# A change to a kernel

A Trainium2 kernel in raw Bass. Each change is traced through the code before it is run; then its result is given, and at the end why.

## The inputs

From the reference program:

~~~python
kernel_name = 'mk_early_fusion_d1_tok_img1024_r4_2d6fa3'
~~~

The reference program's inputs, by name, type and shape:

~~~text
x: float32 [16, 3, 96, 96]
txt: float32 [16, 77, 256]
L0_tok_ln1_g: float32 [768]
L0_tok_ln1_b: float32 [768]
L0_tok_W_proj: float32 [768, 256]
L0_tok_b_proj: float32 [256]
L0_tok_ln2_g: float32 [256]
L0_tok_ln2_b: float32 [256]
L0_tok_cls_token: float32 [1, 1, 256]
L0_tok_pos_emb: float32 [1, 37, 256]
L0_attn_W_dq: float32 [128, 256]
L0_attn_W_uq: float32 [256, 128]
L0_attn_W_dkv: float32 [128, 256]
L0_attn_W_uk: float32 [256, 128]
L0_attn_W_uv: float32 [256, 128]
L0_attn_W_o: float32 [256, 256]
L0_ffn_Wg: float32 [8, 256, 256]
L0_ffn_Wu: float32 [8, 256, 256]
L0_ffn_Wd: float32 [8, 256, 256]
L0_ffn_Wr: float32 [256, 8]
L0_ffn_temperature: float32 [1]
~~~

## The kernel

This version passes the check below. Parts that the changes do not touch are left out, as marked.

~~~python
from contextlib import ExitStack
import concourse.bass as bass
from concourse import mybir
F32 = mybir.dt.float32
F32R = mybir.dt.float32r
BF16 = mybir.dt.bfloat16
I32 = mybir.dt.int32
ALU = mybir.AluOpType
ACT = mybir.ActivationFunctionType
AX = mybir.AxisListType
NI = 16
NPATCH = 36
NTXT = 77
T = 1 + NPATCH + NTXT
C = 256
KT = C // 128
PD = 768
PT = PD // 128
G = NI // 2
GP = 2 * NPATCH
TG = 2 * T
NC = NI // 4
TC = 4 * T
NH = 16
HS = C // NH
L = 128
NPAIR = NH // 2
NE = 8
EW = 6 * C
EPS = 1e-5
MASKED = -3.0e38
RSQRT_SEED = float(0x5F3759DF)
REP = 4
AW = 3 * C + 2 * NPAIR * 128
LEAD = 8
GOLDEN_CENTER = 0.36787944117144233
GOLDEN_LOWER = 0.5 - 0.28768207245178085
GOLDEN_UPPER = 0.5
def settle(eng, past):
    eng.sem_inc(past, 1)
class Steps:
    def __init__(self, eng, sem, start=0):
        self.eng, self.sem, self.start, self.n = eng, sem, start, 0
    def __call__(self, instruction):
        instruction.then_inc(self.sem, 1)
        self.n += 1
    def join(self):
        self.eng.wait_ge(self.sem, self.start + self.n)
    def then(self, instruction):
        self(instruction)
        self.join()
def three_pass(pe, out, whi, wlo, xhi, xlo, first, last):
    pe.matmul(out, whi, xhi, start=first, stop=False)
    pe.matmul(out, wlo, xhi, start=False, stop=False)
    return pe.matmul(out, whi, xlo, start=False, stop=last)
def build(nc, patches, txt, by_column, W_proj, by_row, pos_emb, first_token, attn_weights, expert_weights,
          Wr, temperature, out):
    wscratch = nc.dram_tensor("routing_rows", (NI, NE, T), F32, kind="Internal").ap()
    with ExitStack() as ctx:
        def sb(where, name, shape, dt=F32):
            return where.enter_context(nc.sbuf_tensor(name, shape, dt))
        def sem(name):
            return ctx.enter_context(nc.semaphore(name))
        def psum(name, width):
            return ctx.enter_context(nc.psum_tensor(name, [128, width], F32))
        ring = [psum(f"ring{i}", 1024) for i in range(2)]
        trans = psum("trans", 512)
        proj_a = psum("proj_a", 512)
        proj_b = psum("proj_b", 512)
        psY = psum("psY", 512)
        h = sb(ctx, "h", [T, NI, C])
        wh = sb(ctx, "expert_w_hi", [128, NE * EW], F32R)
        ident = sb(ctx, "ident", [128, 128])
        ident_b = sb(ctx, "ident_b", [128, 128], BF16)
        stats = sb(ctx, "stats", [128, 4, 12])
        mv = sb(ctx, "mv", [128, NI, 2])
        rstd = sb(ctx, "rstd", [128, NI])
        offset = sb(ctx, "offset", [128, NI])
        nt = sb(ctx, "newton", [128, 2, NI])
        early = ExitStack()
        praw = sb(early, "praw", [GP, G, PD])
        z = sb(early, "z", [GP, G, C])
# ... lines 83 to 92 left out
        column = sb(upto_attention, "column", [128, 2 * PT + 6])
        pick = sb(upto_attention, "pick", [128, 4, T], F32R)
        embedding = ExitStack()
        pn = [sb(embedding, f"pn{b}", [GP, PD]) for b in range(2)]
        zs = [sb(embedding, f"zs{b}", [128, PT, GP]) for b in range(2)]
        zT = [sb(embedding, f"zT{b}", [128, PT, GP]) for b in range(2)]
        emb = [sb(embedding, f"emb{b}", [GP, C]) for b in range(2)]
        zn = [sb(embedding, f"zn{b}", [GP, C]) for b in range(2)]
        zg = [sb(embedding, f"zg{b}", [GP, C]) for b in range(2)]
        wproj = sb(embedding, "wproj", [128, PT, C])
        rows = sb(embedding, "rows", [GP, 3, C])
        pos = sb(embedding, "pos", [GP, C])
        posb = sb(embedding, "posb", [GP, C])
        cls = sb(embedding, "cls", [1, 3, C])
        embedding.close()
        attention = ExitStack()
        xn = sb(attention, "xn", [T, 2, C])
        xh = sb(attention, "xh", [128, KT, TG], F32R)
        xl = sb(attention, "xl", [128, KT, TG], F32R)
        cdh = sb(attention, "cdh", [128, 2, TG], F32R)
        cdl = sb(attention, "cdl", [128, 2, TG], F32R)
        stacks = [sb(attention, f"stacks{b}", [128, 2, NPAIR, TG], F32R) for b in range(2)]
        vals = [sb(attention, f"vals{b}", [T, 2, NH, HS + 1]) for b in range(2)]
        probs = [sb(attention, f"probs{b}", [T, 2, 4, T]) for b in range(2)]
        mx = sb(attention, "mx", [T, 128])
        mrow = sb(attention, "mrow", [128, T], F32R)
        mdiag = sb(attention, "mdiag", [128, 4, T], F32R)
# ... lines 120 to 147 left out
        emb_w_in = sem("emb_w_in")
        cls_in = sem("cls_in")
        cls_made = sem("cls_made")
        patch_in = [sem(f"patch_in{i}") for i in range(2)]
        text_in = sem("text_in")
        cls_put = sem("cls_put")
# ... lines 154 to 160 left out
        pn_ready = sem("pn_ready")
        pnT_ps = sem("pnT_ps")
        ln1_ready = sem("ln1_ready")
        descend_set = sem("descend_set")
        zs_ready = sem("zs_ready")
        zT_ready = sem("zT_ready")
        emb_ps = sem("emb_ps")
        z_ready = sem("z_ready")
        zn_ready = sem("zn_ready")
        posb_ready = sem("posb_ready")
        zg_ready = sem("zg_ready")
        emb_ready = sem("emb_ready")
        emb_put = [sem(f"emb_put{b}") for b in range(2)]
        h_stat = sem("h_stat")
        ln_ready = sem("ln_ready")
        sp_past = sem("sp_past")
        pool_past = sem("pool_past")
        act_past = sem("act_past")
        tiles_set = sem("tiles_set")
# ... lines 180 to 212 left out
        ln3_ready = sem("ln3_ready")
# ... lines 214 to 241 left out
        def dkv(w, k):
            return w[:, k * L:(k + 1) * L]
        def dq(w, k):
            return w[:, C + k * L:C + (k + 1) * L]
        def veff(w):
            return w[:, 2 * C:3 * C]
        def repeated(w, which):
            at = 3 * C + which * NPAIR * 128
            return w[:, at:at + NPAIR * 128].rearrange("p (h r d) -> p h r d", r=REP, d=HS)
        def pair_w(w, which, pair):
            at = 3 * C + (which * NPAIR + pair) * 128
            return w[:, at:at + 128]
        def heads_of(x):
            return x.rearrange("p (h d) -> p h d", d=HS).unsqueeze(2).to_broadcast([128, NH, REP, HS])
        raw_dkvT, raw_dqT, raw_uqT, raw_dq, raw_uk, raw_uv = (raw[:, j * C:(j + 1) * C] for j in range(6))
        raw_o = raw[:, 6 * C:8 * C]
        def expert_w(w, e, part, k, m):
            at = e * EW + part * KT * C + k * C + m * 128
            return w[:, at:at + 128]
# ... lines 261 to 265 left out
        def over_groups(eng, body):
            with eng.Fori(0, G // 2 - 1) as i:
                for b in range(2):
                    body(2 * i + b, b, True, True)
            body(G - 2, 0, True, False)
            body(G - 1, 1, False, False)
        def proj_bank(s):
            return (proj_b, proj_a)[s % 2]
        def stacked(b, s):
            return stacks[b][:, s // 4, 2 * (s % 4):2 * (s % 4) + 2, :]
        @block.sync
        def _(sp):
            for led in leading:
                sp.sem_inc(led, LEAD)
            for i in range(2):
                sp.dma_start(praw[:, 4 * i:4 * i + 4, :],
                             patches[4 * i:4 * i + 4].rearrange("g p d -> p g d")).then_inc(patch_in[i], 16)
            for dst, src in ((wproj[:, :, :], W_proj.rearrange("(k p) n -> p k n", p=128)),
                             (column[:, :], by_column),
                             (rows[:, :, :].rearrange("p a c -> p (a c)"), by_row.partition_broadcast(GP)),
                             (pos[0:NPATCH, :], pos_emb[0, 1:, :]),
                             (pos[NPATCH:GP, :], pos_emb[0, 1:, :])):
                sp.dma_start(dst, src).then_inc(emb_w_in, 16)
            sp.dma_start(raw[:, :], attn_weights).then_inc(attw_in, 16)
            sp.dma_start(cls[0:1, 0:2, :].rearrange("p a c -> p (a c)"), first_token).then_inc(cls_in, 16)
            for i in range(4):
                sp.dma_start(h[1 + NPATCH:T, 4 * i:4 * i + 4, :],
                             txt[4 * i:4 * i + 4].rearrange("b t c -> t b c")).then_inc(text_in, 16)
            sp.wait_ge(cls_made, 1)
            sp.dma_start(h[0:1, :, :], cls[0:1, 2:3, :].to_broadcast([1, NI, C])).then_inc(cls_put, 16)
            with sp.Fori(0, G // 2) as i:
                for b in range(2):
                    sp.wait_ge(emb_ready, LEAD + 2 * i + b + 1)
                    settle(sp, sp_past)
                    for m in range(2):
                        sp.dma_start(h[1:1 + NPATCH, bass.ds(4 * i + 2 * b + m, 1), :],
                                     emb[b][m * NPATCH:(m + 1) * NPATCH, :].unsqueeze(1)
                                     ).then_inc(emb_put[b], 16)
            with sp.Fori(0, NE) as e:
                sp.wait_ge(wl_ready, LEAD + e)
                settle(sp, sp_past)
                sp.dma_start(stage[:, :].unsqueeze(1), expert_weights[:, bass.ds(e, 1), :]).then_inc(stage_in, 16)
            sp.wait_ge(y_added, LEAD + NI)
            sp.wait_ge(wl_ready, LEAD + NE)
            sp.dma_start(wr_raw[:, :, :], Wr.rearrange("(k p) n -> p k n", p=128)).then_inc(wr_in, 16)
            sp.dma_start(temp[:, 0:1], temperature.partition_broadcast(128)).then_inc(wr_in, 16)
            sp.wait_ge(wT_ready, 1)
            sp.dma_start(wscratch.rearrange("i e t -> (i e) t"), wT[:, :]).then_inc(wT_out, 16)
            sp.wait_ge(wT_out, 16)
            with sp.Fori(0, NC) as c:
                for e in range(NE):
                    if e >= 2:
                        sp.wait_ge(wb_ready, LEAD + NE * c + e - 1)
                        settle(sp, sp_past)
                    else:
                        sp.wait_ge(wb_ready, LEAD + NE * c)
                        settle(sp, sp_past)
                    sp.dma_start(wrow[e % 2][0:1, :].rearrange("p (i t) -> p i t", t=T),
                                 wscratch.rearrange("(c i) e t -> e c i t", i=4)[e, bass.ds(c, 1), :, :]
                                 ).then_inc(wrow_in[e % 2], 16)
                sp.wait_ge(res_ready, LEAD + 2 * c + 2)
                settle(sp, sp_past)
                sp.dma_start(out.rearrange("(c i) t n -> t c i n", i=4)[:, bass.ds(c, 1), :, :],
                             res[:, :, :].unsqueeze(1)).then_inc(out_sent, 16)
            sp.wait_ge(out_sent, LEAD + 16 * NC)
        @block.gpsimd
        def _(pool):
# ... lines 333 to 368 left out
            def group(g, b, ahead, further):
                pool.wait_ge(wh_ready, g + 1)
                settle(pool, pool_past)
                pool.tensor_tensor(wl[:, bass.ds(g * EW, EW)], stage[:, :],
                                   wh[:, bass.ds(g * EW, EW)].bitcast(F32), ALU.subtract).then_inc(wl_ready, 1)
                for m in range(2):
                    pool.wait_ge(y_done, LEAD + 2 * g + m + 1)
                    settle(pool, pool_past)
                    row = h[:, bass.ds(2 * g + m, 1), :].rearrange("p a c -> p (a c)")
                    pool.tensor_tensor(row, row, y[:, m, :], ALU.add).then_inc(y_added, 1)
# ... lines 379 to 381 left out
            with pool.Fori(0, NC) as c:
                for e in range(NE):
# ... lines 384 to 391 left out
                    for m in range(2):
# ... lines 393 to 396 left out
                        else:
                            pool.wait_ge(hl_ready, LEAD + 2 * n)
                        pool.tensor_tensor(hf[m][:, :], sg[m][:, :], wu[m][:, :], ALU.mult).then_inc(hf_ready, 1)
        @block.scalar
        def _(act):
            def norm(dst, src, at):
                w = src.shape[0]
                at = bass.ds(at, 1)
                return act.activation(dst, src[:, at, :].rearrange("p a c -> p (a c)"), ACT.Identity,
                                      scale=rstd[0:w, at], bias=offset[0:w, at])
# ... lines 407 to 409 left out
            act.wait_ge(aT_ps, 1)
            act.mul(aT[:, :, :].rearrange("p k n -> p (k n)"), ring[0][:, 0:512], HS ** -0.5).then_inc(aT_ready, 1)
            act.wait_ge(kv_ps, 1)
            act.copy(repeated(attw_h, 1), heads_of(ring[0][:, 512:512 + C])).then_inc(attw_hi, 1)
            act.copy(veff(attw_h), ring[0][:, 512 + C:1024]).then_inc(attw_hi, 1)
            act.wait_ge(ln1_ready, 1)
            with act.Fori(0, G // 2) as i:
                for b in range(2):
                    act.wait_ge(pnT_ps, LEAD + 2 * i)
                    settle(act, act_past)
                    norm(pn[b][:, :], praw, 2 * i + b).then_inc(pn_ready, 1)
            act.wait_ge(ln_ready, 1)
            def normalised(g):
                act.wait_ge(xt_ps, LEAD + g)
                settle(act, act_past)
                for m in range(2):
                    norm(xn[:, m, :], h, 2 * g + m).then_inc(xn_ready, 1)
            def high_x(g):
                act.wait_ge(xt_ps, LEAD + g + 1)
                act.wait_ge(cd_ps, LEAD + g)
                act.copy(xh[:, :, :], trans[:, 0:2 * TG].rearrange("p (k t) -> p k t", k=KT)).then_inc(xh_ready, 1)
            def high_latents(g):
                act.wait_ge(cd_ps, LEAD + g + 1)
                act.wait_ge(v_ps, LEAD + g)
                act.copy(cdh[:, :, :], proj_a[:, 0:2 * TG].rearrange("p (k t) -> p k t", k=2)).then_inc(cdh_ready, 1)
            def high_qk(g, b, s):
                act.wait_ge(qk_ps, 8 * g + s + 1)
                if s == 0:
                    act.wait_ge(st_ps, LEAD + 4 * (g - 1))
                act.copy(stacked(b, s), proj_bank(s)[:, 0:2 * TG].rearrange("p (k t) -> p k t", k=2)).then_inc(qkh_ready, 1)
            def values_out(g, b):
                act.wait_ge(v_ps, LEAD + g + 1)
                act.wait_ge(pv_done, LEAD + 4 * (g - 1))
                act.copy(vals[b][:, :, :, 0:HS], proj_b[0:T, 0:2 * C].rearrange("p (m h d) -> p m h d", m=2, h=NH)).then_inc(v_ready, 1)
            def high_maxima(g):
                act.wait_ge(m_ps, LEAD + g + 1)
                act.wait_ge(mdiag_ready, LEAD + g)
                act.copy(mrow[:, :], trans[:, 0:T]).then_inc(mh_ready, 1)
            def exponentials(g, u):
                act.wait_ge(st_ps, LEAD + 4 * g + u + 1)
                act.wait_ge(pv_done, LEAD + 4 * g + u - 1)
                act.activation(probs[u % 2][:, :, :, :].rearrange("k a j q -> k a (j q)"),
                               ring[u % 2][0:T, :].rearrange("p (a x) -> p a x", a=2)[:, :, 0:4 * T],
                               ACT.Exp).then_inc(exp_done, 1)
            def group(g, b, ahead, further):
# ... lines 455 to 478 left out
                settle(act, act_past)
                act.copy(wh[:, bass.ds(g * EW, EW)], stage[:, :]).then_inc(wh_ready, 1)
            normalised(0)
            high_x(0)
# ... lines 483 to 486 left out
            values_out(0, 0)
            high_x(1)
            high_latents(1)
            high_qk(1, 1, 0)
            over_groups(act, group)
            act.wait_ge(wr_in, 32)
            act.wait_ge(wr_cleared, 2)
            act.copy(wrh[:, :, 0:NE], wr_raw[:, :, :]).then_inc(wrh_ready, 1)
            act.wait_ge(ln3_ready, 1)
            def x2_norm(g, b):
                act.wait_ge(x2t_ps, LEAD + g - 1)
                settle(act, act_past)
                for m in range(2):
                    norm(x2n[b][:, m, :], h, 2 * g + m).then_inc(x2n_ready, 1)
            def x2_high(g, b):
                act.wait_ge(x2t_ps, LEAD + g + 1)
                settle(act, act_past)
                act.copy(x2h[:, :, bass.ds(g * TG, TG)],
                         (trans, proj_a)[b][:, 0:2 * TG].rearrange("p (k t) -> p k t", k=KT)).then_inc(x2h_ready, 1)
            x2_norm(0, 0)
            with act.Fori(0, G // 2 - 1) as i:
# ... lines 508 to 526 left out
            with act.Fori(0, NC) as c:
# ... lines 528 to 538 left out
                act.wait_ge(o_ps, LEAD + c)
                act.copy(oT[:, 0, :], trans[:, 0:TC]).then_inc(oT_ready0, 1)
        @block.vector
        def _(dve):
            step = Steps(dve, dve_step)
            def moments(images, src, width, parts):
                for j, at in enumerate(images):
                    for q in range(parts):
                        step(dve.bn_stats(stats[0:width, j, 6 * q:6 * q + 6], src(j, q)))
                step.join()
                for j, at in enumerate(images):
                    step(dve.bn_aggr(mv[0:width, at, :].rearrange("p a c -> p (a c)") if not isinstance(at, int) else mv[0:width, at, :],
                                     stats[0:width, j, 0:6 * parts]))
            def rsqrt(width, n):
                v, yy, t = nt[0:width, 0, 0:n], rstd[0:width, 0:n], nt[0:width, 1, 0:n]
                step.join()
                step.then(dve.tensor_scalar(v, mv[0:width, 0:n, 1:2].rearrange("p a c -> p (a c)"), EPS, None, ALU.add))
                step.then(dve.tensor_scalar(yy.bitcast(I32), v.bitcast(I32), -0.5, RSQRT_SEED, ALU.mult, ALU.add))
                for _ in range(3):
                    step.then(dve.tensor_tensor(t, yy, yy, ALU.mult))
                    step.then(dve.scalar_tensor_tensor(t, t, -0.5, v, ALU.mult, ALU.mult))
                    step.then(dve.scalar_tensor_tensor(yy, t, 1.5, yy, ALU.add, ALU.mult))
                step.then(dve.scalar_tensor_tensor(offset[0:width, 0:n], mv[0:width, 0:n, 0:1].rearrange("p a c -> p (a c)"),
                                                   -1.0, yy, ALU.mult, ALU.mult))
            dve.wait_ge(cls_in, 16)
            dve.tensor_tensor(cls[0:1, 2, :], cls[0:1, 0, :], cls[0:1, 1, :], ALU.add).then_inc(cls_made, 1)
            for i in range(2):
                dve.wait_ge(patch_in[i], 16)
                if i:
                    step.join()
                moments(range(4 * i, 4 * i + 4),
                        lambda j, q: praw[:, 4 * i + j, q * (PD // 2):(q + 1) * (PD // 2)], GP, 2)
            rsqrt(GP, G)
            dve.sem_inc(ln1_ready, 1)
            dve.wait_ge(attw_hi, 2)
            dve.tensor_tensor(repeated(attw_l, 1), heads_of(ring[0][:, 512:512 + C]), repeated(attw_h, 1).bitcast(F32),
                              ALU.subtract).then_inc(attw_ready, 1)
            dve.tensor_tensor(veff(attw_l), ring[0][:, 512 + C:1024], veff(attw_h).bitcast(F32),
                              ALU.subtract).then_inc(attw_ready, 1)
            dve.wait_ge(emb_w_in, 16 * 5)
            def patch_affine(g, b):
                dve.wait_ge(pnT_ps, LEAD + g + 1)
                dve.wait_ge(emb_ps, LEAD + g - 1)
                dve.tensor_tensor(zs[b][:, :, :], (trans, proj_a)[b][:, 0:PT * GP].rearrange("p (k t) -> p k t", k=PT),
                                  column[:, 0:PT].unsqueeze(2).to_broadcast([128, PT, GP]), ALU.mult).then_inc(zs_ready, 1)
                dve.wait_ge(zs_ready, LEAD + g + 1)
                dve.tensor_tensor(zT[b][:, :, :], zs[b][:, :, :],
                                  column[:, PT:2 * PT].unsqueeze(2).to_broadcast([128, PT, GP]), ALU.add).then_inc(zT_ready, 1)
            def embedded(g, b):
                dve.wait_ge(emb_ps, LEAD + g + 1)
                at = slice(g, g + 1) if isinstance(g, int) else bass.ds(g, 1)
                dve.tensor_tensor(z[:, at, :].rearrange("p a c -> p (a c)"), (proj_b, psY)[b][0:GP, 0:C], rows[:, 0, :],
                                  ALU.add).then_inc(z_ready, 1)
            patch_affine(0, 0)
            with dve.Fori(0, G // 2 - 1) as i:
                patch_affine(2 * i + 1, 1)
                embedded(2 * i, 0)
                patch_affine(2 * i + 2, 0)
                embedded(2 * i + 1, 1)
            patch_affine(G - 1, 1)
            embedded(G - 2, 0)
            embedded(G - 1, 1)
            dve.wait_ge(z_ready, LEAD + G)
            for i in range(2):
                step.join()
                moments(range(4 * i, 4 * i + 4), lambda j, q: z[:, 4 * i + j, :], GP, 1)
            rsqrt(GP, G)
            with dve.Fori(0, G // 2) as i:
                for b in range(2):
                    at = bass.ds(2 * i + b, 1)
                    dve.tensor_scalar(zn[b][:, :], z[:, at, :].rearrange("p a c -> p (a c)"),
                                      mv[0:GP, at, 0:1].rearrange("p a c -> p (a c)"), rstd[0:GP, at],
                                      ALU.subtract, ALU.mult).then_inc(zn_ready, 1)
                    dve.wait_ge(zn_ready, 2 * i + b + 1)
                    dve.wait_ge(emb_ready, LEAD + 2 * i)
                    dve.tensor_tensor(zg[b][:, :], zn[b][:, :], rows[:, 1, :], ALU.mult).then_inc(zg_ready, 1)
            for b in range(2):
                dve.wait_ge(emb_put[b], LEAD + 32 * (G // 2))
            dve.wait_ge(text_in, 64)
            dve.wait_ge(cls_put, 16)
            for i in range(4):
                step.join()
                moments(range(4 * i, 4 * i + 4), lambda j, q: h[:, 4 * i + j, :], T, 1)
            rsqrt(T, NI)
            for b in range(2):
                dve.memset(vals[b][:, :, :, HS:HS + 1], 1.0).then_inc(tiles_set, 1)
            dve.memset(mx[:, :], 0.0).then_inc(tiles_set, 1)
            dve.wait_ge(tiles_set, 3)
            dve.sem_inc(ln_ready, 1)
            def low_x(g):
                dve.wait_ge(xh_ready, g + 1)
                dve.tensor_tensor(xl[:, :, :], trans[:, 0:2 * TG].rearrange("p (k t) -> p k t", k=KT),
                                  xh[:, :, :].bitcast(F32), ALU.subtract).then_inc(xl_ready, 1)
            def low_latents(g):
                dve.wait_ge(cdh_ready, g + 1)
                dve.tensor_tensor(cdl[:, :, :], proj_a[:, 0:2 * TG].rearrange("p (k t) -> p k t", k=2),
                                  cdh[:, :, :].bitcast(F32), ALU.subtract).then_inc(cdl_ready, 1)
            def low_qk(g, b, s):
                dve.wait_ge(qkh_ready, 8 * g + s + 1)
                at = 2 * PT + s // 4
                dve.scalar_tensor_tensor(stacked(b, s), stacked(b, s).bitcast(F32), column[:, at:at + 1],
                                         proj_bank(s)[:, 0:2 * TG].rearrange("p (k t) -> p k t", k=2),
                                         ALU.mult, ALU.add).then_inc(qkl_ready, 1)
            def maximum(g, u):
                m, half = u // 2, u % 2
                if u == 0:
                    dve.wait_ge(m_ps, LEAD + g)
                dve.wait_ge(s_ps, 4 * g + u + 1)
                dve.tensor_reduce(
                    mx[:, :].rearrange("p (a x) -> p a x", a=2)[:, :, NPAIR * m + 4 * half:NPAIR * m + 4 * half + 4],
                    ring[u % 2][0:T, :].rearrange("p (a x) -> p a x", a=2)[:, :, 0:4 * T]
                    .rearrange("p a (j k) -> p a j k", j=4), AX.X, ALU.max).then_inc(max_done, 1)
            def low_maxima(g):
                dve.wait_ge(mh_ready, g + 1)
                for at in (0, 64):
                    dve.tensor_tensor(mrow[at + 32:at + 64, :], trans[at:at + 32, 0:T],
                                      mrow[at:at + 32, :].bitcast(F32), ALU.subtract).then_inc(ml_ready, 1)
                dve.wait_ge(ml_ready, LEAD + 2 * g + 2)
                dve.wait_ge(st_ps, LEAD + 4 * g)
                dve.tensor_tensor(mdiag[:, :, :], mrow[:, :].bitcast(F32).unsqueeze(1).to_broadcast([128, 4, T]),
                                  column[:, 2 * PT + 2:2 * PT + 6].unsqueeze(2).to_broadcast([128, 4, T]),
                                  ALU.mult).then_inc(mdiag_ready, 1)
            def divide(g, m):
                dve.wait_ge(pv_done, LEAD + 4 * g + 2 * m + 2)
                heads = psY[0:T, 0:NH * (HS + 1)].rearrange("p (h d) -> p h d", h=NH)
                dve.reciprocal(rden[:, m, :], heads[:, :, HS:HS + 1].rearrange("p h d -> p (h d)")).then_inc(rden_ready, 1)
                dve.wait_ge(rden_ready, 2 * g + m + 1)
                dve.wait_ge(y_added, LEAD + 2 * g + m - 1)
                dve.tensor_tensor(y[:, m, :].rearrange("p (h d) -> p h d", h=NH), heads[:, :, 0:HS],
                                  rden[:, m, :].unsqueeze(2).to_broadcast([T, NH, HS]), ALU.mult).then_inc(y_done, 1)
# ... lines 669 to 689 left out
                low_qk(0, 0, s)
            low_x(1)
            low_latents(1)
            maximum(0, 0)
            low_qk(1, 1, 0)
            over_groups(dve, group)
            dve.wait_ge(y_added, LEAD + NI)
            for i in range(4):
                step.join()
                moments(range(4 * i, 4 * i + 4), lambda j, q: h[:, 4 * i + j, :], T, 1)
            rsqrt(T, NI)
            dve.sem_inc(ln3_ready, 1)
            dve.memset(wrh[:, :, :].bitcast(F32), 0.0).then_inc(wr_cleared, 1)
            dve.memset(wrl[:, :, :].bitcast(F32), 0.0).then_inc(wr_cleared, 1)
            dve.wait_ge(wr_cleared, 2)
            dve.wait_ge(wrh_ready, 1)
            dve.tensor_tensor(wrl[:, :, 0:NE], wr_raw[:, :, :], wrh[:, :, 0:NE].bitcast(F32), ALU.subtract).then_inc(wr_ready, 1)
            with dve.Fori(0, G // 2) as i:
                for b in range(2):
                    dve.wait_ge(x2h_ready, 2 * i + b + 1)
                    at = bass.ds((2 * i + b) * TG, TG)
                    dve.tensor_tensor(x2l[:, :, at], (trans, proj_a)[b][:, 0:2 * TG].rearrange("p (k t) -> p k t", k=KT),
                                      x2h[:, :, at].bitcast(F32), ALU.subtract).then_inc(x2l_ready, 1)
            step.then(dve.reciprocal(temp[:, 1:2], temp[:, 0:1]))
            def grid(k):
                return rt[:, k, :]
            def by_image(k):
                return rt[:, k, :].rearrange("p (i e) -> p i e", e=NE)
            def spread(k):
                return rs[:, k, :].unsqueeze(2).to_broadcast([T, NI, NE])
            dve.wait_ge(lg_ps, NC)
            dve.tensor_scalar(grid(0), psY[0:T, 0:NI * NE], temp[0:T, 1:2], None, ALU.mult).then_inc(lg_ready, 1)
            dve.wait_ge(route_exp, 1)
            step.then(dve.tensor_scalar(grid(1), grid(1), 1.0, None, ALU.add))
# ... lines 724 to 744 left out
            def normalise(k):
                step.then(dve.tensor_reduce(rs[:, 3, :], by_image(k), AX.X, ALU.add))
                step.then(dve.tensor_scalar(rs[:, 3, :], rs[:, 3, :], 1e-8, None, ALU.max))
                step.then(dve.reciprocal(rs[:, 3, :], rs[:, 3, :]))
                return dve.tensor_tensor(by_image(k), by_image(k), spread(3), ALU.mult)
# ... lines 750 to 754 left out
            with dve.Fori(0, NC) as c:
# ... lines 756 to 766 left out
                dve.wait_ge(o_ps, LEAD + c)
                dve.tensor_copy(oT[:, 1, :], proj_a[:, 0:TC]).then_inc(oT_ready1, 1)
                dve.wait_ge(o_ps, LEAD + c + 1)
                dve.wait_ge(out_sent, LEAD + 16 * c)
                for half, ps in enumerate((proj_b, psY)):
                    dve.tensor_tensor(res[:, 2 * half:2 * half + 2, :], h[:, bass.ds(4 * c + 2 * half, 2), :],
                                      ps[0:T, :].rearrange("p (i n) -> p i n", i=2), ALU.add).then_inc(res_ready, 1)
        @block.tensor
        def _(pe):
# ... lines 776 to 784 left out
            last.then_inc(kv_ps, 1)
            pe.wait_ge(ident_ready, 4)
            pe.wait_ge(emb_w_in, 16 * 5)
            def patch_transposes(g, b):
                pe.wait_ge(pn_ready, g + 1)
                pe.wait_ge(zs_ready, LEAD + g - 1)
                for k in range(PT):
                    last = pe.transpose((trans, proj_a)[b][:, k * GP:(k + 1) * GP], pn[b][:, k * 128:(k + 1) * 128],
                                        ident[0:GP, 0:GP])
                last.then_inc(pnT_ps, 1)
            def embed(g, b):
                pe.wait_ge(zT_ready, g + 1)
                pe.wait_ge(z_ready, LEAD + g - 1)
                for k in range(PT):
                    last = pe.matmul((proj_b, psY)[b][0:GP, 0:C], zT[b][:, k, :], wproj[:, k, :],
                                     start=(k == 0), stop=(k == PT - 1))
                last.then_inc(emb_ps, 1)
            patch_transposes(0, 0)
            with pe.Fori(0, G // 2 - 1) as i:
                patch_transposes(2 * i + 1, 1)
                embed(2 * i, 0)
                patch_transposes(2 * i + 2, 0)
                embed(2 * i + 1, 1)
            patch_transposes(G - 1, 1)
            embed(G - 2, 0)
            embed(G - 1, 1)
            pe.wait_ge(attw_ready, 4)
            pe.wait_ge(pick_ready, 8)
            def tokens_transposed(g):
                pe.wait_ge(xn_ready, 2 * g + 2)
                pe.wait_ge(ml_ready, LEAD + 2 * (g - 1))
                for m in range(2):
                    for k in range(KT):
                        last = pe.transpose(trans[:, k * TG + m * T:k * TG + (m + 1) * T],
                                            xn[:, m, k * 128:(k + 1) * 128], ident[0:T, 0:T])
                last.then_inc(xt_ps, 1)
            def latents(g, j):
                if j == 0:
                    pe.wait_ge(xh_ready, g + 1)
                    pe.wait_ge(xl_ready, g + 1)
                    pe.wait_ge(qkl_ready, LEAD + 8 * g)
                w = (dkv, dq)[j]
                for k in range(KT):
                    last = three_pass(pe, proj_a[:, j * TG:(j + 1) * TG], w(attw_h, k), w(attw_l, k),
                                      xh[:, k, :], xl[:, k, :], k == 0, k == KT - 1)
                if j == 1:
                    last.then_inc(cd_ps, 1)
# ... lines 832 to 845 left out
            def project_v(g):
                pe.wait_ge(qkl_ready, LEAD + 8 * g + 7)
                for m in range(2):
                    ch, cl = cdh[:, 0, m * T:(m + 1) * T], cdl[:, 0, m * T:(m + 1) * T]
                    o = proj_b[0:T, m * C:(m + 1) * C]
                    pe.matmul(o, ch, veff(attw_h), start=True, stop=False)
                    pe.matmul(o, ch, veff(attw_l), start=False, stop=False)
                    last = pe.matmul(o, cl, veff(attw_h), start=False, stop=True)
                last.then_inc(v_ps, 1)
# ... lines 855 to 875 left out
            def scores(g, b, u):
                if u == 0:
                    pe.wait_ge(qkl_ready, LEAD + 8 * g + 8)
                if u < 2:
                    pe.wait_ge(exp_done, LEAD + 4 * g + u - 1)
                else:
                    pe.wait_ge(max_done, 4 * g + u - 1)
                score(g, b, u, True).then_inc(s_ps, 1)
            def maxima_transposed(g, ahead):
                pe.wait_ge(max_done, 4 * g + 4)
                if ahead:
                    pe.wait_ge(xl_ready, g + 2)
                pe.transpose(trans[:, 0:T], mx[:, :], ident[0:T, 0:T]).then_inc(m_ps, 1)
            def transposed_scores(g, b, u):
                if u >= 2:
                    pe.wait_ge(exp_done, LEAD + 4 * g + u - 1)
                score(g, b, u, False).then_inc(st_ps, 1)
            def weighted(g, b, u, part):
                m, half = u // 2, u % 2
                if part == 0:
                    pe.wait_ge(exp_done, LEAD + 4 * g + u + 1)
                    if u == 0:
                        pe.wait_ge(v_ready, LEAD + g + 1)
                    if half == 0:
                        pe.wait_ge(y_done, LEAD + 2 * g + m)
                for j in range(2 * part, 2 * part + 2):
                    for par in range(2):
                        head = 2 * (4 * half + j) + par
                        last = pe.matmul(psY[0:T, head * (HS + 1):(head + 1) * (HS + 1)], probs[u % 2][:, par, j, :],
                                         vals[b][:, m, head, :], start=True, stop=True)
                if part == 1:
                    last.then_inc(pv_done, 1)
# ... lines 908 to 981 left out
            def gate_up(c, e):
                n = NE * c + e
                at = slice(c * TC, (c + 1) * TC) if isinstance(c, int) else bass.ds(c * TC, TC)
                for m in range(2):
                    pe.wait_ge(sg_ready, LEAD + (2 * n + m - 1 if e else 2 * n))
                    pe.wait_ge(wu_ready, LEAD + (2 * n + m - 1 if e else 2 * n))
                    for part in range(2):
                        for k in range(KT):
                            last = three_pass(pe, ring[m][:, part * 512:part * 512 + TC], expert_w(wh, e, part, k, m),
                                              expert_w(wl, e, part, k, m), x2h[:, k, at], x2l[:, k, at],
                                              k == 0, k == KT - 1)
                    last.then_inc(gu_ps, 1)
# ... lines 994 to 1028 left out
def kernel(x, txt, L0_tok_ln1_g, L0_tok_ln1_b, L0_tok_W_proj, L0_tok_b_proj, L0_tok_ln2_g, L0_tok_ln2_b,
# ... lines 1030 to 1035 left out
    def tiles(w):
        w = np.asarray(w)
        return w.reshape(-1, 128, w.shape[1]).transpose(1, 0, 2).reshape(128, -1)
# ... lines 1039 to 1045 left out
        "by_column": np.concatenate([tiles(np.asarray(v).reshape(PD, 1)) for v in (L0_tok_ln1_g, L0_tok_ln1_b)] + [low, place], 1),
# ... lines 1047 to 1057 left out
    for name, a in laid_out.items():
        a = np.ascontiguousarray(a)
        arrays[f"in_{name}"] = a
        args.append(nc.dram_tensor(f"in_{name}", a.shape, mybir.dt.from_np(a.dtype), kind="ExternalInput").ap())
    out = nc.dram_tensor("out_tokens", (NI, T, C), F32, kind="ExternalOutput").ap()
# ... lines 1063 to 1066 left out
~~~

## The check

Each version is built for the chip and then run in the instruction-level simulator with its race detector on. The run must end, and the outputs must be finite and agree with the reference within bounds. A version can fail by a data race, a semaphore race, a deadlock, NaN or inf, wrong values, a read of memory that it has not written, or a refusal by the build. The simulator fills memory that was never written with NaN and refuses most reads of bytes that still belong to an earlier tile. The race detector takes semaphore waits and drains, with what follows from them, as order. Queue order serves between TensorE's matmuls and transposes, except in the row-tile case below; on another engine it does not order a compute instruction's write after an earlier compute instruction's read, whatever the distance. It also counts as data races, when nothing orders them, two engines on one PSUM bank and 32-partition quadrant, reads included; two matmuls from different row tiles of one tiling mode into one bank and quadrant; and two Pool instructions in which different Q7 cores both read or both write the same 16 partitions, the cores being counted from each operand's start partition. A wait on an engine's compute instruction covers its earlier compute instructions. Most reads of SBUF or PSUM bytes last written under another tensor's name are refused, padding included.

## Change 1, to the kernel above

~~~diff
--- before.py
+++ after.py
@@ -73,10 +73,10 @@
         ident = sb(ctx, "ident", [128, 128])
         ident_b = sb(ctx, "ident_b", [128, 128], BF16)
         stats = sb(ctx, "stats", [128, 4, 12])
-        mv = sb(ctx, "mv", [128, NI, 2])
-        rstd = sb(ctx, "rstd", [128, NI])
-        offset = sb(ctx, "offset", [128, NI])
-        nt = sb(ctx, "newton", [128, 2, NI])
+        mv = sb(ctx, "mv", [128, NI + G, 2])
+        rstd = sb(ctx, "rstd", [128, NI + G])
+        offset = sb(ctx, "offset", [128, NI + G])
+        nt = sb(ctx, "newton", [128, 2, NI + G])
         early = ExitStack()
         praw = sb(early, "praw", [GP, G, PD])
         z = sb(early, "z", [GP, G, C])
@@ -93,17 +93,17 @@
         column = sb(upto_attention, "column", [128, 2 * PT + 6])
         pick = sb(upto_attention, "pick", [128, 4, T], F32R)
         embedding = ExitStack()
-        pn = [sb(embedding, f"pn{b}", [GP, PD]) for b in range(2)]
+        pn = [sb(embedding, f"pn{b}", [GP, PD]) for b in range(4)]
         zs = [sb(embedding, f"zs{b}", [128, PT, GP]) for b in range(2)]
         zT = [sb(embedding, f"zT{b}", [128, PT, GP]) for b in range(2)]
+        wproj = sb(embedding, "wproj", [128, PT, C])
+        cls = sb(embedding, "cls", [1, 3, C])
+        pos = sb(embedding, "pos", [GP, C])
         emb = [sb(embedding, f"emb{b}", [GP, C]) for b in range(2)]
         zn = [sb(embedding, f"zn{b}", [GP, C]) for b in range(2)]
         zg = [sb(embedding, f"zg{b}", [GP, C]) for b in range(2)]
-        wproj = sb(embedding, "wproj", [128, PT, C])
         rows = sb(embedding, "rows", [GP, 3, C])
-        pos = sb(embedding, "pos", [GP, C])
         posb = sb(embedding, "posb", [GP, C])
-        cls = sb(embedding, "cls", [1, 3, C])
         embedding.close()
         attention = ExitStack()
         xn = sb(attention, "xn", [T, 2, C])
@@ -112,8 +112,8 @@
         cdh = sb(attention, "cdh", [128, 2, TG], F32R)
         cdl = sb(attention, "cdl", [128, 2, TG], F32R)
         stacks = [sb(attention, f"stacks{b}", [128, 2, NPAIR, TG], F32R) for b in range(2)]
+        probs = [sb(attention, f"probs{b}", [T, 2, 4, T]) for b in range(2)]
         vals = [sb(attention, f"vals{b}", [T, 2, NH, HS + 1]) for b in range(2)]
-        probs = [sb(attention, f"probs{b}", [T, 2, 4, T]) for b in range(2)]
         mx = sb(attention, "mx", [T, 128])
         mrow = sb(attention, "mrow", [128, T], F32R)
         mdiag = sb(attention, "mdiag", [128, 4, T], F32R)
@@ -277,20 +277,21 @@
         def _(sp):
             for led in leading:
                 sp.sem_inc(led, LEAD)
-            for i in range(2):
+            def patches_in(i):
                 sp.dma_start(praw[:, 4 * i:4 * i + 4, :],
                              patches[4 * i:4 * i + 4].rearrange("g p d -> p g d")).then_inc(patch_in[i], 16)
-            for dst, src in ((wproj[:, :, :], W_proj.rearrange("(k p) n -> p k n", p=128)),
-                             (column[:, :], by_column),
-                             (rows[:, :, :].rearrange("p a c -> p (a c)"), by_row.partition_broadcast(GP)),
-                             (pos[0:NPATCH, :], pos_emb[0, 1:, :]),
-                             (pos[NPATCH:GP, :], pos_emb[0, 1:, :])):
-                sp.dma_start(dst, src).then_inc(emb_w_in, 16)
+            patches_in(0)
             sp.dma_start(raw[:, :], attn_weights).then_inc(attw_in, 16)
+            sp.dma_start(column[:, :], by_column).then_inc(emb_w_in, 16)
+            sp.dma_start(wproj[:, :, :], W_proj.rearrange("(k p) n -> p k n", p=128)).then_inc(emb_w_in, 16)
+            patches_in(1)
+            sp.dma_start(rows[:, :, :].rearrange("p a c -> p (a c)"), by_row.partition_broadcast(GP)).then_inc(emb_w_in, 16)
+            sp.dma_start(pos[0:NPATCH, :], pos_emb[0, 1:, :]).then_inc(emb_w_in, 16)
+            sp.dma_start(pos[NPATCH:GP, :], pos_emb[0, 1:, :]).then_inc(emb_w_in, 16)
             sp.dma_start(cls[0:1, 0:2, :].rearrange("p a c -> p (a c)"), first_token).then_inc(cls_in, 16)
-            for i in range(4):
-                sp.dma_start(h[1 + NPATCH:T, 4 * i:4 * i + 4, :],
-                             txt[4 * i:4 * i + 4].rearrange("b t c -> t b c")).then_inc(text_in, 16)
+            for i in range(2):
+                sp.dma_start(h[1 + NPATCH:T, 8 * i:8 * i + 8, :],
+                             txt[8 * i:8 * i + 8].rearrange("b t c -> t b c")).then_inc(text_in, 16)
             sp.wait_ge(cls_made, 1)
             sp.dma_start(h[0:1, :, :], cls[0:1, 2:3, :].to_broadcast([1, NI, C])).then_inc(cls_put, 16)
             with sp.Fori(0, G // 2) as i:
@@ -412,13 +413,14 @@
             act.wait_ge(kv_ps, 1)
             act.copy(repeated(attw_h, 1), heads_of(ring[0][:, 512:512 + C])).then_inc(attw_hi, 1)
             act.copy(veff(attw_h), ring[0][:, 512 + C:1024]).then_inc(attw_hi, 1)
-            act.wait_ge(ln1_ready, 1)
-            with act.Fori(0, G // 2) as i:
-                for b in range(2):
-                    act.wait_ge(pnT_ps, LEAD + 2 * i)
-                    settle(act, act_past)
-                    norm(pn[b][:, :], praw, 2 * i + b).then_inc(pn_ready, 1)
+            for half in range(2):
+                act.wait_ge(ln1_ready, half + 1)
+                for b in range(4):
+                    act.wait_ge(pnT_ps, LEAD + 4 * half + b - 3)
+                    norm(pn[b][:, :], praw, 4 * half + b).then_inc(pn_ready, 1)
             act.wait_ge(ln_ready, 1)
+            act.wait_ge(pnT_ps, LEAD + G)
+            act.wait_ge(emb_ps, LEAD + G)
             def normalised(g):
                 act.wait_ge(xt_ps, LEAD + g)
                 settle(act, act_past)
@@ -487,12 +489,13 @@
             values_out(0, 0)
             high_x(1)
             high_latents(1)
+            act.wait_ge(ln_ready, 2)
             high_qk(1, 1, 0)
             over_groups(act, group)
             act.wait_ge(wr_in, 32)
             act.wait_ge(wr_cleared, 2)
             act.copy(wrh[:, :, 0:NE], wr_raw[:, :, :]).then_inc(wrh_ready, 1)
-            act.wait_ge(ln3_ready, 1)
+            act.wait_ge(ln3_ready, 2)
             def x2_norm(g, b):
                 act.wait_ge(x2t_ps, LEAD + g - 1)
                 settle(act, act_past)
@@ -549,33 +552,40 @@
                 for j, at in enumerate(images):
                     step(dve.bn_aggr(mv[0:width, at, :].rearrange("p a c -> p (a c)") if not isinstance(at, int) else mv[0:width, at, :],
                                      stats[0:width, j, 0:6 * parts]))
-            def rsqrt(width, n):
-                v, yy, t = nt[0:width, 0, 0:n], rstd[0:width, 0:n], nt[0:width, 1, 0:n]
+            def rsqrt(width, first, n):
+                at = slice(first, first + n)
+                v, yy, t = nt[0:width, 0, at], rstd[0:width, at], nt[0:width, 1, at]
                 step.join()
-                step.then(dve.tensor_scalar(v, mv[0:width, 0:n, 1:2].rearrange("p a c -> p (a c)"), EPS, None, ALU.add))
+                step.then(dve.tensor_scalar(v, mv[0:width, at, 1:2].rearrange("p a c -> p (a c)"), EPS, None, ALU.add))
                 step.then(dve.tensor_scalar(yy.bitcast(I32), v.bitcast(I32), -0.5, RSQRT_SEED, ALU.mult, ALU.add))
                 for _ in range(3):
                     step.then(dve.tensor_tensor(t, yy, yy, ALU.mult))
                     step.then(dve.scalar_tensor_tensor(t, t, -0.5, v, ALU.mult, ALU.mult))
                     step.then(dve.scalar_tensor_tensor(yy, t, 1.5, yy, ALU.add, ALU.mult))
-                step.then(dve.scalar_tensor_tensor(offset[0:width, 0:n], mv[0:width, 0:n, 0:1].rearrange("p a c -> p (a c)"),
+                step.then(dve.scalar_tensor_tensor(offset[0:width, at], mv[0:width, at, 0:1].rearrange("p a c -> p (a c)"),
                                                    -1.0, yy, ALU.mult, ALU.mult))
-            dve.wait_ge(cls_in, 16)
-            dve.tensor_tensor(cls[0:1, 2, :], cls[0:1, 0, :], cls[0:1, 1, :], ALU.add).then_inc(cls_made, 1)
+            def token_moments(half, ready):
+                for i in (2 * half, 2 * half + 1):
+                    step.join()
+                    moments(range(4 * i, 4 * i + 4), lambda j, q: h[:, 4 * i + j, :], T, 1)
+                rsqrt(T, 8 * half, 8)
+                dve.sem_inc(ready, 1)
             for i in range(2):
                 dve.wait_ge(patch_in[i], 16)
                 if i:
                     step.join()
                 moments(range(4 * i, 4 * i + 4),
                         lambda j, q: praw[:, 4 * i + j, q * (PD // 2):(q + 1) * (PD // 2)], GP, 2)
-            rsqrt(GP, G)
-            dve.sem_inc(ln1_ready, 1)
+                rsqrt(GP, 4 * i, 4)
+                dve.sem_inc(ln1_ready, 1)
             dve.wait_ge(attw_hi, 2)
             dve.tensor_tensor(repeated(attw_l, 1), heads_of(ring[0][:, 512:512 + C]), repeated(attw_h, 1).bitcast(F32),
                               ALU.subtract).then_inc(attw_ready, 1)
             dve.tensor_tensor(veff(attw_l), ring[0][:, 512 + C:1024], veff(attw_h).bitcast(F32),
                               ALU.subtract).then_inc(attw_ready, 1)
             dve.wait_ge(emb_w_in, 16 * 5)
+            dve.wait_ge(cls_in, 16)
+            dve.tensor_tensor(cls[0:1, 2, :], cls[0:1, 0, :], cls[0:1, 1, :], ALU.add).then_inc(cls_made, 1)
             def patch_affine(g, b):
                 dve.wait_ge(pnT_ps, LEAD + g + 1)
                 dve.wait_ge(emb_ps, LEAD + g - 1)
@@ -589,42 +599,38 @@
                 at = slice(g, g + 1) if isinstance(g, int) else bass.ds(g, 1)
                 dve.tensor_tensor(z[:, at, :].rearrange("p a c -> p (a c)"), (proj_b, psY)[b][0:GP, 0:C], rows[:, 0, :],
                                   ALU.add).then_inc(z_ready, 1)
-            patch_affine(0, 0)
-            with dve.Fori(0, G // 2 - 1) as i:
-                patch_affine(2 * i + 1, 1)
-                embedded(2 * i, 0)
-                patch_affine(2 * i + 2, 0)
-                embedded(2 * i + 1, 1)
-            patch_affine(G - 1, 1)
-            embedded(G - 2, 0)
+            def second_norm(half):
+                dve.wait_ge(z_ready, LEAD + 4 * half + 4)
+                step.join()
+                moments(range(NI + 4 * half, NI + 4 * half + 4), lambda j, q: z[:, 4 * half + j, :], GP, 1)
+                rsqrt(GP, NI + 4 * half, 4)
+                with dve.Fori(2 * half, 2 * half + 2) as i:
+                    for b in range(2):
+                        at = bass.ds(2 * i + b, 1)
+                        dve.tensor_scalar(zn[b][:, :], z[:, at, :].rearrange("p a c -> p (a c)"),
+                                          mv[0:GP, NI:, :][:, at, 0:1].rearrange("p a c -> p (a c)"), rstd[0:GP, NI:][:, at],
+                                          ALU.subtract, ALU.mult).then_inc(zn_ready, 1)
+                        dve.wait_ge(zn_ready, 2 * i + b + 1)
+                        dve.wait_ge(emb_ready, LEAD + 2 * i + b - 1)
+                        dve.tensor_tensor(zg[b][:, :], zn[b][:, :], rows[:, 1, :], ALU.mult).then_inc(zg_ready, 1)
+            for half in range(2):
+                patch_affine(4 * half, 0)
+                for g in range(4 * half + 1, 4 * half + 4):
+                    patch_affine(g, g % 2)
+                    if g == 5:
+                        second_norm(0)
+                    embedded(g - 1, (g - 1) % 2)
+                if half == 0:
+                    embedded(3, 1)
+            dve.wait_ge(text_in, 32)
+            dve.wait_ge(cls_put, 16)
+            dve.wait_ge(pn_ready, G)
+            for b in range(2):
+                dve.wait_ge(emb_put[b], LEAD + 64)
+            token_moments(0, ln_ready)
             embedded(G - 1, 1)
-            dve.wait_ge(z_ready, LEAD + G)
-            for i in range(2):
-                step.join()
-                moments(range(4 * i, 4 * i + 4), lambda j, q: z[:, 4 * i + j, :], GP, 1)
-            rsqrt(GP, G)
-            with dve.Fori(0, G // 2) as i:
-                for b in range(2):
-                    at = bass.ds(2 * i + b, 1)
-                    dve.tensor_scalar(zn[b][:, :], z[:, at, :].rearrange("p a c -> p (a c)"),
-                                      mv[0:GP, at, 0:1].rearrange("p a c -> p (a c)"), rstd[0:GP, at],
-                                      ALU.subtract, ALU.mult).then_inc(zn_ready, 1)
-                    dve.wait_ge(zn_ready, 2 * i + b + 1)
-                    dve.wait_ge(emb_ready, LEAD + 2 * i)
-                    dve.tensor_tensor(zg[b][:, :], zn[b][:, :], rows[:, 1, :], ALU.mult).then_inc(zg_ready, 1)
-            for b in range(2):
-                dve.wait_ge(emb_put[b], LEAD + 32 * (G // 2))
-            dve.wait_ge(text_in, 64)
-            dve.wait_ge(cls_put, 16)
-            for i in range(4):
-                step.join()
-                moments(range(4 * i, 4 * i + 4), lambda j, q: h[:, 4 * i + j, :], T, 1)
-            rsqrt(T, NI)
-            for b in range(2):
-                dve.memset(vals[b][:, :, :, HS:HS + 1], 1.0).then_inc(tiles_set, 1)
-            dve.memset(mx[:, :], 0.0).then_inc(tiles_set, 1)
-            dve.wait_ge(tiles_set, 3)
-            dve.sem_inc(ln_ready, 1)
+            second_norm(1)
+            dve.wait_ge(emb_ps, LEAD + G)
             def low_x(g):
                 dve.wait_ge(xh_ready, g + 1)
                 dve.tensor_tensor(xl[:, :, :], trans[:, 0:2 * TG].rearrange("p (k t) -> p k t", k=KT),
@@ -690,15 +696,19 @@
                 low_qk(0, 0, s)
             low_x(1)
             low_latents(1)
+            for b in range(2):
+                dve.wait_ge(emb_put[b], LEAD + 128)
+            token_moments(1, ln_ready)
+            for b in range(2):
+                dve.memset(vals[b][:, :, :, HS:HS + 1], 1.0).then_inc(tiles_set, 1)
+            dve.memset(mx[:, :], 0.0).then_inc(tiles_set, 1)
+            dve.wait_ge(tiles_set, 3)
             maximum(0, 0)
             low_qk(1, 1, 0)
             over_groups(dve, group)
             dve.wait_ge(y_added, LEAD + NI)
-            for i in range(4):
-                step.join()
-                moments(range(4 * i, 4 * i + 4), lambda j, q: h[:, 4 * i + j, :], T, 1)
-            rsqrt(T, NI)
-            dve.sem_inc(ln3_ready, 1)
+            token_moments(0, ln3_ready)
+            token_moments(1, ln3_ready)
             dve.memset(wrh[:, :, :].bitcast(F32), 0.0).then_inc(wr_cleared, 1)
             dve.memset(wrl[:, :, :].bitcast(F32), 0.0).then_inc(wr_cleared, 1)
             dve.wait_ge(wr_cleared, 2)
@@ -785,30 +795,28 @@
             last.then_inc(kv_ps, 1)
             pe.wait_ge(ident_ready, 4)
             pe.wait_ge(emb_w_in, 16 * 5)
-            def patch_transposes(g, b):
+            def patch_transposes(g, k):
                 pe.wait_ge(pn_ready, g + 1)
                 pe.wait_ge(zs_ready, LEAD + g - 1)
-                for k in range(PT):
-                    last = pe.transpose((trans, proj_a)[b][:, k * GP:(k + 1) * GP], pn[b][:, k * 128:(k + 1) * 128],
+                for n in range(PT):
+                    last = pe.transpose((trans, proj_a)[k % 2][:, n * GP:(n + 1) * GP], pn[k][:, n * 128:(n + 1) * 128],
                                         ident[0:GP, 0:GP])
                 last.then_inc(pnT_ps, 1)
-            def embed(g, b):
+            def embed(g, k):
                 pe.wait_ge(zT_ready, g + 1)
                 pe.wait_ge(z_ready, LEAD + g - 1)
-                for k in range(PT):
-                    last = pe.matmul((proj_b, psY)[b][0:GP, 0:C], zT[b][:, k, :], wproj[:, k, :],
-                                     start=(k == 0), stop=(k == PT - 1))
+                for n in range(PT):
+                    last = pe.matmul((proj_b, psY)[k % 2][0:GP, 0:C], zT[k % 2][:, n, :], wproj[:, n, :],
+                                     start=(n == 0), stop=(n == PT - 1))
                 last.then_inc(emb_ps, 1)
-            patch_transposes(0, 0)
-            with pe.Fori(0, G // 2 - 1) as i:
-                patch_transposes(2 * i + 1, 1)
-                embed(2 * i, 0)
-                patch_transposes(2 * i + 2, 0)
-                embed(2 * i + 1, 1)
-            patch_transposes(G - 1, 1)
-            embed(G - 2, 0)
-            embed(G - 1, 1)
+            with pe.Fori(0, 2) as i:
+                patch_transposes(4 * i, 0)
+                for k in range(1, 4):
+                    patch_transposes(4 * i + k, k)
+                    embed(4 * i + k - 1, k - 1)
+                embed(4 * i + 3, 3)
             pe.wait_ge(attw_ready, 4)
+            pe.wait_ge(z_ready, LEAD + G)
             pe.wait_ge(pick_ready, 8)
             def tokens_transposed(g):
                 pe.wait_ge(xn_ready, 2 * g + 2)
@@ -893,6 +901,7 @@
             def weighted(g, b, u, part):
                 m, half = u // 2, u % 2
                 if part == 0:
+                    pe.wait_ge(tiles_set, 3)
                     pe.wait_ge(exp_done, LEAD + 4 * g + u + 1)
                     if u == 0:
                         pe.wait_ge(v_ready, LEAD + g + 1)
~~~

### Trace

1. Hunks, in order.
- `mv`, `rstd`, `offset`, `nt` grow from NI=16 to NI+G=24 columns.
- `pn` goes from 2 to 4 buffers; `wproj`, `cls`, `pos` move ahead of `emb`.
- `probs` moves ahead of `vals`.
- SP: input DMAs reordered; text in two DMAs of 8 images.
- ACT: patch norms become static in two halves, pn[0..3]; waits on `pnT_ps`, `emb_ps`, and `ln_ready` 2 and `ln3_ready` 2 are added.
- DVE: `rsqrt(width, first, n)`, `token_moments`, `second_norm`; `cls` add moved later; embedding order rewritten; `vals`/`mx` memsets moved after `low_latents(1)`.
- PE: one `Fori(0, 2)` of four groups; waits on `z_ready` and `tiles_set` added.

2. Space and layout. Both stacks open at one base.
Embedding bytes: pn 0–12288, zs –15744, zT –19200, wproj –25344, cls –28416, pos –29440, emb –31488, zn –33536, zg –35584, rows –38656, posb –39680.
Attention bytes: xn 0–2048, xh –3872, xl –5696, cdh –7520, cdl –9344, stacks0 –23936, stacks1 –38528, probs0 –42176, probs1 –45824, vals –50176, then mx.
Embedding stays the smaller, so the extra pn costs nothing. The four statistics tensors add 64+32+32+64 = 192 bytes. The total cannot be formed because some allocations are left out.

3. SP waits. `emb_w_in` still receives five increments and its printed waiters want 80, so order is immaterial. `text_in` receives 2*16=32 and DVE waits for 32. Images 0–7 and 8–15 are covered. SP stops at `cls_made` 1. Does the later `cls` add form a cycle? DVE first needs `patch_in`, `attw_hi`, `emb_w_in`, `cls_in`, all fed by DMAs issued before that SP wait. No cycle.

4. ACT patch norms. For g=4*half+b the wait is `LEAD + g - 3`. g=0..3 pass on the lead; g=4 wants one transpose group, the one that read pn[0]; g=7 wants four, and group 3 read pn[3]. Exact. `ln1_ready` is incremented after rsqrt columns 0–3, then 4–7; its last step is joined. Integer `bass.ds` is already exercised by `normalised(0)`.

5. PE against DVE. PE: T0 T1 E0 T2 E1 T3 E2 E3, T4 T5 E4 T6 E5 T7 E6 E7. DVE: A0 A1 D0 A2 D1 A3 D2 D3, A4 A5 N0 D4 A6 D5 A7 D6, tokens, D7, N1.
First: T2 wants zs count 1 (A0); A2 wants E0. Middle: E3 wants A3 and z count 2 (D1); D3 wants E3; A4 wants T4 and E2; E5 wants A5 and D3. Last: A7 wants T7 and E5; E7 wants A7 and z count 6 (D5), issued before the token block. Every need is met earlier, so no cycle.
Banks: trans/proj_a follow k%2, which equals g%2; `zs_ready` LEAD+g-1 closes group g-2's read. proj_b/psY: `z_ready` LEAD+g-1 closes D(g-2). The zs rewrite at g follows the wait after zs(g-1), which covers zT(g-2)'s earlier read.

6. `second_norm`. z[0..3] are complete through `z_ready` LEAD+4, z[4..7] through LEAD+8. Loop trips are i=0,1 then 2,3; `zn_ready` targets run 1..8 without a gap. Does the rewrite of zg[b] outrun Pool? At g the wait is emb_ready >= LEAD+g-1, meaning groups 0..g-2 have finished. At g=2 that is one, the user of zg[0]; at g=7 six, through group 5. zn[b] rewritten at g was read by zg(g-2); the wait after zn(g-1) covers it.
`mv[0:GP, NI:, :][:, at, 0:1]` gives columns 16–23, where `moments(range(NI + 4*half, ...))` and `rsqrt(GP, NI + 4*half, 4)` wrote. The scalar is [72,1] fp32, legal.

7. Statistics reuse. `token_moments(0, ln_ready)` overwrites rstd/offset 0–7, which ACT read for patches. `dve.wait_ge(pn_ready, G)` closes it. stats are reused only after `step.join()`. mv and nt columns were last read by joined steps. `token_moments(1)` touches columns 8–15 while ACT reads 0–3: disjoint.

8. h at the first token block. `emb_put[b]` LEAD+64: each group adds 32, so groups 0,2 and 1,3 give 64 each, images 0–7. Could a later group meet the count? Group 4's zn comes from N1, later on DVE, so no. Pool's embedding lines are partly left out, and N0 has supplied zg for four groups. Text and cls waits cover the remaining rows. Later DMAs write images 8–15, which only DVE's own `token_moments(1, ln_ready)`, behind the `emb_put` LEAD+128 waits, reads before `ln_ready` 2 in the printed prologue; the ACT group body is left out, but it follows that wait.

9. Overlay hazards, the riskiest part, since N1 and Pool still use emb, zn, zg, rows while attention starts. ACT writes xn/xh/cdh/stacks0 (0–23936) over pn, zs, zT, wproj: `act.wait_ge(pnT_ps, LEAD + G)` and `act.wait_ge(emb_ps, LEAD + G)` close the PE reads, and E7 implies A7's reads of zs. DVE writes xl/cdl/stacks0 after its own `emb_ps` LEAD+G.
stacks1 begins at 23936: the first piece, 23936–25760, lies on wproj and cls; the cls DMA is closed by `cls_put`. Later pieces reach emb, zn, zg, rows. DVE waits both `emb_put` at LEAD+128, then increments `ln_ready`; ACT waits for 2 before `high_qk(1, 1, 0)`. Pool's reads precede those DMAs through `emb_ready`. probs0 covers rows' end and posb, and exponentials are only in the group body, after the same wait. z itself lay beside the embedding stack while both were live, hence not under xn.

10. PSUM at the handover. D7 reads psY late; PE's `z_ready` LEAD+G precedes all attention work. A6/A7 reads of trans and proj_a are earlier on DVE than D7, thus covered.

11. Moved memsets. `values_out(0,0)` on ACT writes vals columns 0:HS, and DVE's memset writes HS:HS+1. Are these the same bytes? Each 17-element row splits 16 and 1, disjoint fp32 words in SBUF. PE reads both: `tiles_set` 3 and `v_ready` stand before the matmul. mx: DVE waits `tiles_set` 3 before `maximum(0, 0)`, and PE waits `max_done`. Their bytes lie beyond the embedding stack.

12. Second-token-block deadlock check. DVE reaches it after `low_latents(1)`, which needs ACT's `high_latents(1)`, placed before ACT's `ln_ready` 2 wait. `v_ps` LEAD+1 needs qkl LEAD+7, given in the prologue. `emb_put` LEAD+128 needs N1, Pool and SP only. No circle. For ln3, both halves follow `y_added` LEAD+NI and ACT waits for 2.

13. Weighing. No fault was found. The riskiest new access is the write into stacks1 over emb/zn/zg, closed by `act.wait_ge(ln_ready, 2)` behind the `emb_put` LEAD+128 waits. The residue is the left-out Pool and group lines. The forecast is a pass.

Verdict before the run: it passes the check (chance of passing: 82 in 100).

### Result

The version passed the check.

## Why change 1 passed

A near version failed with a data race:

~~~text
RaceCondition: Single-core race (core 0)
READ(pn0) without proper synchronization with prior op WRITE(pn0) which is Activation instruction #10, but this READ is only synchronized with Activation instructions through #8.
Prior Instruction I-701 : ACT Activation wait:S[pnT_ps]>=9 out=[dt.float32@pn0_set:[[768, 72], [1, 768]]] in=[dt.float32@praw_set+3072:[[6144, 72], [1, 768]], dt.float32@offset_set+4:[[16, 72], [1, 1]], dt.float32@rstd_set+4:[[16, 72], [1, 1]], 0] func=ActivationFunctionType.Identity  update:S[pn_ready]++1
[cut]
~~~

From that version to this one (the hunks that bear on the fault; 2 others are left out):

~~~diff
--- before.py
+++ after.py
@@ -797,27 +796,24 @@
             pe.wait_ge(ident_ready, 4)
             pe.wait_ge(emb_w_in, 16 * 5)
-            def patch_transposes(g, b):
+            def patch_transposes(g, k):
                 pe.wait_ge(pn_ready, g + 1)
                 pe.wait_ge(zs_ready, LEAD + g - 1)
-                for k in range(PT):
-                    last = pe.transpose((trans, proj_a)[b][:, k * GP:(k + 1) * GP], pn[b][:, k * 128:(k + 1) * 128],
+                for n in range(PT):
+                    last = pe.transpose((trans, proj_a)[k % 2][:, n * GP:(n + 1) * GP], pn[k][:, n * 128:(n + 1) * 128],
                                         ident[0:GP, 0:GP])
                 last.then_inc(pnT_ps, 1)
-            def embed(g, b):
+            def embed(g, k):
                 pe.wait_ge(zT_ready, g + 1)
                 pe.wait_ge(z_ready, LEAD + g - 1)
-                for k in range(PT):
-                    last = pe.matmul((proj_b, psY)[b][0:GP, 0:C], zT[b][:, k, :], wproj[:, k, :],
-                                     start=(k == 0), stop=(k == PT - 1))
+                for n in range(PT):
+                    last = pe.matmul((proj_b, psY)[k % 2][0:GP, 0:C], zT[k % 2][:, n, :], wproj[:, n, :],
+                                     start=(n == 0), stop=(n == PT - 1))
                 last.then_inc(emb_ps, 1)
-            patch_transposes(0, 0)
-            with pe.Fori(0, G // 2 - 1) as i:
-                patch_transposes(2 * i + 1, 1)
-                embed(2 * i, 0)
-                patch_transposes(2 * i + 2, 0)
-                embed(2 * i + 1, 1)
-            patch_transposes(G - 1, 1)
-            embed(G - 2, 0)
-            embed(G - 1, 1)
+            with pe.Fori(0, 2) as i:
+                patch_transposes(4 * i, 0)
+                for k in range(1, 4):
+                    patch_transposes(4 * i + k, k)
+                    embed(4 * i + k - 1, k - 1)
+                embed(4 * i + 3, 3)
             pe.wait_ge(attw_ready, 4)
             pe.wait_ge(z_ready, LEAD + G)
~~~

The place most likely to break is the patch buffer hand-over between ACT and PE. ACT writes group g = 4*half + b into `pn[b]`, four buffers, after `pnT_ps` reaches LEAD + g - 3, so group 4 may overwrite `pn[0]` once only group 0 has been transposed. That is safe only if PE reads group g from `pn[g % 4]`. `patch_transposes(4 * i + k, k)` with `pn[k][:, n * 128:(n + 1) * 128]` does so, while `k % 2` keeps the banks two-way.

The near version's PE passed b = 0 or 1 and read `pn[b]`, so group 2 read `pn[0]`. In the message, I-701 waits `pnT_ps`>=9 (LEAD + 1), takes `praw_set+3072` = 4*768 and writes `pn0`: it is group 4's norm. It is Activation #10, so #8 is group 2's, exactly what `pn_ready` >= 3 covers. The read is therefore group 2's transpose, taken from the wrong buffer. Wrong values there too are likely, not run.

The deciding rule comes from the code and the message: a reuse wait counted for four buffers protects only a reader that also rotates through four. Of the overlay, `stacks1` over `emb`, `zn`, `zg` and `rows` is held by `act.wait_ge(ln_ready, 2)` behind `emb_put` LEAD + 128; the part over `pn`, `zs`, `zT` and `wproj` is held by the `pnT_ps` and `emb_ps` waits for LEAD + G.

On a chip. No chip run of this version is shown, and a pass in the simulator leaves that open.

The trace in hindsight. Step 4 decided it, with `g=4 wants one transpose group, the one that read pn[0]`, and its `LEAD + g - 3` counts recount correctly. It asserts the PE side, though, without quoting `pn[k]`; step 5 gives only that k%2 equals g%2. The byte maps, 192 added bytes, `emb_ready` and `emb_put` counts recount as written. Steps 8 and 9 rest partly on left-out Pool lines ("Pool's reads precede those DMAs"), step 9 also on left-out allocations for z, and step 12 on partly unprinted prologue calls. The pass settles these for the simulator only.

To carry over. When a writer's buffer rotation is deepened and its reuse wait loosened to match, check that the reader in the other engine indexes the same number of buffers with the same group index, separately from the depth of its PSUM bank rotation.
